# A change to a kernel

A Trainium2 kernel in raw Bass. Each change is traced through the code before it is run; then its result is given, and at the end why.

## The inputs

The reference program's inputs, by name, type and shape:

~~~text
x: float32 [6250, 128]
src: int32 [100000]
dst: int32 [100000]
edge_attr_32: float32 [100000, 32]
L0_gnn_l0_W0: float32 [128, 128]
L0_gnn_l0_b0: float32 [128]
L0_gnn_l0_W1: float32 [128, 128]
L0_gnn_l0_b1: float32 [128]
L0_gnn_l0_mbn_g: float32 [128]
L0_gnn_l0_mbn_b: float32 [128]
L0_gnn_l0_bn_g: float32 [128]
L0_gnn_l0_bn_b: float32 [128]
L0_gnn_l1_W0: float32 [128, 128]
L0_gnn_l1_b0: float32 [128]
L0_gnn_l1_W1: float32 [128, 128]
L0_gnn_l1_b1: float32 [128]
L0_gnn_l1_mbn_g: float32 [128]
L0_gnn_l1_mbn_b: float32 [128]
L0_gnn_l1_bn_g: float32 [128]
L0_gnn_l1_bn_b: float32 [128]
L1_gnn_W_self: float32 [4, 128, 128]
L1_gnn_W_neigh: float32 [4, 128, 128]
L1_gnn_bias: float32 [4, 128]
L2_gnn_W_message: float32 [128, 160]
L2_gnn_W_node: float32 [128, 128]
L2_gnn_W1: float32 [128, 256]
L2_gnn_b1: float32 [128]
L2_gnn_ln1_g: float32 [128]
L2_gnn_ln1_b: float32 [128]
L2_gnn_W2: float32 [128, 128]
L2_gnn_b2: float32 [128]
L2_gnn_ln2_g: float32 [128]
L2_gnn_ln2_b: float32 [128]
L2_gnn_ln_g: float32 [128]
L2_gnn_ln_b: float32 [128]
L3_gnn_W1: float32 [128, 128]
L3_gnn_b1: float32 [128]
L3_gnn_W2: float32 [128, 128]
L3_gnn_b2: float32 [128]
~~~

## The kernel

This version passes the check below. Parts that the changes do not touch are left out, as marked.

~~~python
from contextlib import ExitStack
import concourse.bass as bass
from concourse import mybir
F32 = mybir.dt.float32
F16 = mybir.dt.float16
BF16 = mybir.dt.bfloat16
F8 = mybir.dt.float8e4
I32 = mybir.dt.int32
ALU = mybir.AluOpType
ACT = mybir.ActivationFunctionType
AX = mybir.AxisListType.X
AXY = mybir.AxisListType.XY
P = 128
D = 128
N = 6250
E = 100000
DE = 32
# ... lines 18 to 24 left out
HALF = STRIP // 2
# ... lines 26 to 28 left out
NL = 2 * NT
# ... lines 30 to 64 left out
    def at(self, value):
        return self.base + value
# ... lines 67 to 74 left out
class Core:
# ... lines 76 to 82 left out
    def sem(self, name, fresh=False):
        if name not in self.sems and self.spare and not fresh:
            self.sems[name] = self.spare.pop()
        elif name not in self.sems:
# ... lines 87 to 99 left out
def set_constants(k, pool):
# ... lines 101 to 108 left out
    g.memset(k.gather[:, :, :], 1.0 / D).then_inc(fill.h, 1)
# ... lines 110 to 131 left out
def first_stage(k, x, src, dst, small):
    nc = k.nc
    NCHK = NSUP // 2
    with ExitStack() as own:
        def sb(name, shape, dt):
            return own.enter_context(nc.sbuf_tensor(name, shape, dt))
# ... lines 138 to 141 left out
        mv = sb("mv", [P, NL, 2], F32)
# ... lines 143 to 148 left out
        first = sb("first", [P, 1], F32)
# ... lines 150 to 165 left out
        seen = sb("seen", [P, 3], F32)
# ... lines 167 to 199 left out
        with nc.Block() as block:
            @block.sync
            def _(sp):
# ... lines 203 to 214 left out
                sp.sem_inc(row_in.h, 1)
# ... lines 216 to 233 left out
            def _(pool):
# ... lines 235 to 243 left out
                last = pool.to_reg(2 * E)
# ... lines 245 to 259 left out
            def _(dve):
                V = nc.vector
                done = [0]
                def link(ins):
                    done[0] += 1
                    ins.then_inc(chain.h, 1)
                    dve.wait_ge(chain.h, chain.at(done[0]))
                def moments(i):
                    a, b = XQ[i]
                    dve.wait_ge(x_in[i].h, x_in[i].at(32 if i == 3 else 16))
                    for n in range(a, b):
                        ins = V.bn_stats(stats[:, n, :], xn[:, n, :])
                    link(ins)
                    for n in range(a, b):
                        ins = V.bn_aggr(mv[:, n, :], stats[:, n, :])
                    ins.then_inc(stat_ok.h, 1)
# ... lines 276 to 281 left out
                def rests(i):
                    a, b = XQ[i]
                    dve.wait_ge(hi_ok.h, hi_ok.at(i + 1))
                    V.scalar_tensor_tensor(k.hs[:, a:b, 1, :], xn[:, a:b, :], 2.0 ** LN_SCALE, k.hs[:, a:b, 0, :],
                                           ALU.mult, ALU.subtract).then_inc(lo_ok.h, 1)
                def row_count(i):
# ... lines 288 to 293 left out
                    dve.sem_inc(counted.h, 1)
                    V.tensor_scalar(offi[:, i:i + 1], off[:, i:i + 1], float(E), 2.0, ALU.min, ALU.mult
                                    ).then_inc(offs_ok.h, 1)
                def windows(n):
# ... lines 298 to 309 left out
                    V.scalar_tensor_tensor(junk[at].rearrange("p g e -> p (g e)"),
                                           dl[at].rearrange("p g e -> p (g e)"), 0.5,
                                           ones[:, 0:1].to_broadcast([P, w * P]), ALU.is_lt, ALU.mult,
                                           accum_out=seen[:, n:n + 1]).then_inc(seen_ok.h, 1)
# ... lines 314 to 321 left out
                V.tensor_copy(first[:, :], di[:, 0:1]).then_inc(firsts_T.h, 1)
# ... lines 323 to 327 left out
                for i in range(NWG):
                    ins = V.scalar_tensor_tensor(junk[:, i, :], firsts[:, :], starts[:, i:i + 1],
# ... lines 330 to 351 left out
                for g in range(2):
                    ins = V.tensor_scalar(cdl[:, g, :], chunk[:, g, :, :].rearrange("q p i -> q (p i)"),
# ... lines 354 to 360 left out
                V.scalar_tensor_tensor(caway[:, :], caway[:, :], 0.5,
                                       ones[0:NCHK, 0:1].to_broadcast([NCHK, 8 * P]), ALU.is_lt, ALU.mult,
                                       accum_out=seen[0:NCHK, 2:3]).then_inc(seen_ok.h, 1)
# ... lines 364 to 376 left out
            def _(pe):
# ... lines 378 to 399 left out
                for n, (g0, g1) in enumerate(WHALF):
# ... lines 401 to 409 left out
                    if n == 1:
                        pe.wait_ge(seen_ok.h, seen_ok.at(3))
                        T.matmul(tot[:, 0:3], full[:, :], seen[:, :], start=True, stop=True).then_inc(summed.h, 1)
            @block.scalar
            def _(act):
                A = nc.scalar
# ... lines 416 to 437 left out
                def normal(i):
                    a, b = XQ[i]
                    act.wait_ge(inv_ok.h, inv_ok.at(i + 1))
                    act.wait_ge(x_T.h, x_T.at(-(-b // 4)))
                    for n in range(a, b):
                        A.activation(xn[:, n, :], xn[:, n, :], ACT.Relu, scale=rstd[:, n:n + 1],
                                     bias=shift[:, n:n + 1]).then_inc(y_ok.h, 1)
                    act.wait_ge(y_ok.h, y_ok.at(b))
                    A.activation(k.hs[:, a:b, 0, :], xn[:, a:b, :], ACT.Copy, scale=2.0 ** LN_SCALE
                                 ).then_inc(hi_ok.h, 1)
                def root(i):
# ... lines 449 to 451 left out
                    A.activation(rstd[:, a:b], mv[:, a:b, 1], ACT.Sqrt, bias=k.eps[:, 0:1]).then_inc(std_ok.h, 1)
# ... lines 453 to 469 left out
                for g in range(2):
                    for i in range(4):
                        ins = A.activation(
# ... lines 473 to 475 left out
                ins.then_inc(loc_out.h, 1)
# ... lines 477 to 495 left out
def build_tables(k):
    nc = k.nc
    with ExitStack() as own:
        def sb(name, shape, dt):
            return own.enter_context(nc.sbuf_tensor(name, shape, dt))
        def ps(name, shape, dt):
            return own.enter_context(nc.psum_tensor(name, shape, dt))
        S = sb("S", [P, 2, NBW, SRC_W], BF16)
# ... lines 504 to 518 left out
        with nc.Block() as block:
            @block.sync
            def _(sp):
                sp.wait_ge(set_ok.h, set_ok.at(2))
                sp.dma_start(k.table[:, :, NP // 2:TU].rearrange("b l u -> l b u"),
                             empty[:, :].unsqueeze(1).to_broadcast([P, NS, TU - NP // 2])).then_inc(empty_out.h, 16)
                units = stage[:, :, :, :].rearrange("p s b c -> p (s b c)").bitcast(F16).rearrange(
                    "p (s b u) -> p s b u", s=2, u=SU)
                for s in range(NU):
                    for u0, u1 in ((0, SU),) if s < NU - 1 else ((0, SU // 2), (SU // 2, SU)):
                        sp.wait_ge(moved.h, moved.at((2 * s + (1 if u1 < SU else 2)) * NQUAD))
                        sp.sem_inc(turn_sp.h, 1)
                        sp.dma_start(k.table[:, :, s * SU + u0:s * SU + u1].rearrange("b l u -> l b u"),
                                     units[:, s % 2, :, u0:u1]).then_inc(stored[s % 2].h, 16)
# ... lines 533 to 577 left out
            def _(act):
                A = nc.scalar
# ... lines 580 to 629 left out
def prepare(k, tbuf):
# ... lines 631 to 643 left out
    with ExitStack() as own:
        def sb(name, shape, dt):
            return own.enter_context(nc.sbuf_tensor(name, shape, dt))
# ... lines 647 to 653 left out
        with nc.Block() as block:
# ... lines 655 to 663 left out
            def _(pe):
# ... lines 665 to 673 left out
                for i, (raw, to) in enumerate(crossed):
                    T.matmul(k.bank[i][0:to.shape[0], 0:D], raw, k.W["up_m"], start=True, stop=True).then_inc(w_T.h, 1)
# ... lines 676 to 684 left out
            def _(act):
# ... lines 686 to 689 left out
                for i, (raw, to) in enumerate(crossed):
                    act.wait_ge(w_T.h, w_T.at(NJ + i + 1))
                    nc.scalar.activation(to, k.bank[i][0:to.shape[0], 0:D], ACT.Copy).then_inc(w_out.h, 1)
# ... lines 693 to 695 left out
                act.dma_start(k.C[:, :], k.factors[0:1, :].to_broadcast([P, NP])).then_inc(k.sem("c_in").h, 16)
            @block.vector
            def _(dve):
                V = nc.vector
                done = [0]
                def link(ins):
                    done[0] += 1
                    ins.then_inc(chain.h, 1)
                    dve.wait_ge(chain.h, chain.at(done[0]))
# ... lines 705 to 738 left out
def small_loads(k, w):
# ... lines 740 to 743 left out
    turned = [("msg", w["L2_gnn_W_message"][:, 0:D]), ("node", w["L2_gnn_W_node"]),
              ("up_h", w["L2_gnn_W1"][:, 0:D]), ("up_m", w["L2_gnn_W1"][:, D:2 * D]), ("down", w["L2_gnn_W2"])]
# ... lines 746 to 759 left out
    loads += [(k.raw_e[:, i * DE:(i + 1) * DE], w["L2_gnn_W_message"][:, D:D + DE], w_in) for i in range(3)]
    loads += [(k.W[name], a, w_in) for name, a in straight]
    loads.append((k.weights[3 * DE:3 * DE + 1, n, :], w["L2_gnn_b1"].rearrange("(a f) -> a f", a=1), w_in))
# ... lines 763 to 767 left out
def layer_norm(k, src, dst, squares, gain=None, shift=None, add=False):
# ... lines 769 to 773 left out
    def at(c):
        return slice(c * CH, (c + 1) * CH)
    def wave(w):
        return range(w * WCH, (w + 1) * WCH)
    with nc.Block() as block:
        @block.tensor
        def _(pe):
            def means(c):
                if c >= 2:
                    pe.wait_ge(centred.h, centred.at(c - 1))
                if add:
                    pe.wait_ge(added.h, added.at(c + 1))
                    pe.sem_inc(turn.h, 1)
# ... lines 787 to 800 left out
            for w in range(NW):
                pe.wait_ge(inverse.h, inverse.at(4 * w + 4))
                pe.wait_ge(moved.h, moved.at(w + 1))
                for c in wave(w):
                    if c >= 2:
                        pe.wait_ge(final.h, final.at(c - 1))
                    nc.tensor.matmul(k.bank[4 + c % 2][:, 0:CH], k.spread[:, c - w * WCH, :],
                                     k.parts[:, w, :], start=True, stop=True).then_inc(spread.h, 1)
        @block.vector
        def _(dve):
            V = nc.vector
            def centre(c):
                dve.wait_ge(mean.h, mean.at(c + 1))
                V.tensor_tensor(dst[:, at(c)], src[:, at(c)], k.bank[c % 2][:, 0:CH], ALU.subtract
# ... lines 815 to 833 left out
            for w in range(NW):
                dve.wait_ge(rooted.h, rooted.at(w + 1))
                root, hi = k.rstd[0:WCH, w, :], k.parts[0:WCH, w, :]
# ... lines 837 to 840 left out
                V.tensor_tensor(root, root, hi, ALU.subtract).then_inc(inverse.h, 1)
                dve.wait_ge(middle.h, middle.at(w + 1))
                V.tensor_tensor(k.parts[64:64 + WCH, w, :], root, k.middle[0:WCH, w, :], ALU.subtract
# ... lines 844 to 847 left out
        def _(act):
            A = nc.scalar
# ... lines 850 to 852 left out
            def shift_in(c):
                act.wait_ge(final.h, final.at(c + 1))
                A.activation(dst[:, at(c)], dst[:, at(c)], ACT.Identity, bias=shift)
# ... lines 856 to 865 left out
            def split(w):
# ... lines 867 to 869 left out
                A.activation(k.parts[32:32 + WCH, w, :], k.middle[0:WCH, w, :], ACT.Copy).then_inc(moved.h, 1)
# ... lines 871 to 878 left out
def product(k, terms, dst, func, bias, stats=False, tbuf=None):
    nc = k.nc
    summed, moved = k.sem("summed"), k.sem("moved")
    with nc.Block() as block:
# ... lines 883 to 897 left out
        def _(act):
            act.sem_inc(moved.h, 2)
# ... lines 900 to 904 left out
        def _(dve):
            if stats:
                for c in range(NCH):
                    n = CH if c < NCH - 1 else LASTCH
                    dve.wait_ge(moved.h, moved.at(2 + c + 1))
                    nc.vector.bn_stats(k.bn_stats[:, c, :], dst[:, c * CH:c * CH + n])
    k.advance(summed=NCH, moved=NCH + 2)
def batch_norm_relu(k, v, gain, shift):
    nc = k.nc
    stat, bn_root, bn_scaled = k.sem("bn_stat"), k.sem("bn_root"), k.sem("bn_scaled")
    st, mv = k.bn_stats, k.bn_mv
    with nc.Block() as block:
        @block.vector
        def _(dve):
            V = nc.vector
            V.bn_aggr(mv[:, 0:2], st[:, :, :].rearrange("p a b -> p (a b)")).then_inc(stat.h, 1)
            dve.wait_ge(bn_root.h, bn_root.at(1))
            V.reciprocal(mv[:, 3:4], mv[:, 2:3]).then_inc(stat.h, 1)
            dve.wait_ge(stat.h, stat.at(2))
            V.tensor_tensor(mv[:, 4:5], mv[:, 3:4], gain, ALU.mult).then_inc(stat.h, 1)
            dve.wait_ge(stat.h, stat.at(3))
            with dve.Fori(0, NU) as s:
                at = cols(s, STRIP)
                V.tensor_scalar(v[:, at], v[:, at], mv[:, 0:1], mv[:, 4:5], ALU.subtract, ALU.mult
                                ).then_inc(bn_scaled.h, 1)
        @block.scalar
        def _(act):
            act.wait_ge(stat.h, stat.at(1))
            nc.scalar.activation(mv[:, 2:3], mv[:, 1:2], ACT.Sqrt, bias=k.eps[:, 0:1]).then_inc(bn_root.h, 1)
            with act.Fori(0, NU) as s:
                act.wait_ge(bn_scaled.h, bn_scaled.at(s + 1))
                at = cols(s, STRIP)
                nc.scalar.activation(v[:, at], v[:, at], ACT.Relu, bias=shift)
# ... lines 938 to 940 left out
NSG = -(-NS // 4)
# ... lines 942 to 948 left out
    at = i % NBUF * 4 * SU
# ... lines 950 to 952 left out
def width(g):
    return min(4, NS - 4 * g)
def load_turned(k, sp, tbuf, g, h, n=4):
    for b in range(n):
        slot = h * 4 + b
        sp.dma_start_transpose(
            tbuf[:, slot * TU:(slot + 1) * TU].rearrange("p (j l) -> p j l", l=P),
            k.table[bass.ds(g * 4 + b, 1), :, :].rearrange("a l u -> (a l) u")
            ).then_inc(k.sem(f"table_in{slot}").h, 16)
# ... lines 962 to 964 left out
def turned_done(k):
    for h in range(2):
        for b in range(4):
            k.sem(f"table_in{h * 4 + b}").base += 16 * len([g for g in range(h, NSG, 2) if b < width(g)])
def split_and_pool(k, v, at, dst, factor, weight=None, own=None, load_factor=True, layer=None):
# ... lines 970 to 972 left out
def split_rows(k, v, over_src, at, weight, own, tbuf, keep):
# ... lines 974 to 984 left out
    with nc.Block() as block:
# ... lines 986 to 993 left out
        def _(dve):
# ... lines 995 to 997 left out
            for g in range(ng):
                w, rows = min(4, nb - 4 * g), nodes(4 * g)
                dve.wait_ge(hi_ok.h, hi_ok.at(g + 1))
                V.scalar_tensor_tensor(k.hs[0:rows, 4 * g:4 * g + w, 1, :],
                                       k.bank[g % 4][0:rows, 0:w * P].rearrange("p (a f) -> p a f", f=P), scale[0:rows],
                                       k.hs[0:rows, 4 * g:4 * g + w, 0, :], ALU.mult, ALU.subtract
# ... lines 1004 to 1027 left out
def pool_neighbours(k, dst, factor, own, tbuf, load_factor, v, layer, at_scale):
# ... lines 1029 to 1037 left out
    with nc.Block() as block:
        @block.sync
        def _(sp):
            def piece(s, i):
                sp.wait_ge(used.h, used.at(s * NH + i + 1))
                sp.sem_inc(turn.h, 1)
# ... lines 1044 to 1050 left out
        def _(pe):
            def self_product(s):
                for h in range(2):
                    pe.wait_ge(moved.h, moved.at(2 * s + h + 1))
                    pe.sem_inc(turn_pe.h, 1)
# ... lines 1056 to 1058 left out
            def strip(s):
                for i, (t, lo, hi) in enumerate(PIECES):
                    b = i % NBUF
                    pe.wait_ge(a_in[b].h, a_in[b].at(s * (16 * NH // NBUF) + 16 * (i // NBUF + 1)))
                    pe.sem_inc(turn_pe.h, 1)
                    counts = tbuf[:, b * 4 * SU:(b + 1) * 4 * SU].bitcast(F8)
                    for h in range(2):
                        if i == 0:
                            pe.wait_ge(acc_read.h, acc_read.at(s * 2 + h + 1))
                            pe.sem_inc(turn_pe.h, 1)
# ... lines 1069 to 1081 left out
                        elif i == NH - 1:
# ... lines 1083 to 1085 left out
            pe.sem_inc(used.h, NBUF)
# ... lines 1087 to 1089 left out
        def _(act):
            if load_factor:
                act.wait_ge(used.h, used.at(2 * NBUF))
                act.dma_start(k.C[:, :], k.factors[factor:factor + 1, :].to_broadcast([P, NP])).then_inc(fac_in.h, 16)
# ... lines 1094 to 1100 left out
        def _(dve):
            V = nc.vector
            scale = k.scales[:, 1, at_scale:at_scale + 1]
            dve.sem_inc(acc_read.h, 2)
            if layer is not None:
                dve.sem_inc(moved.h, 2)
# ... lines 1107 to 1110 left out
            with dve.Fori(0, NU) as s:
                for h in range(2):
# ... lines 1113 to 1117 left out
                    if factor is None:
                        ins = V.tensor_scalar(dst[:, at], acc[h][:, 0:HALF], scale, None, ALU.mult)
                    else:
                        ins = V.scalar_tensor_tensor(dst[:, at], acc[h][:, 0:HALF], scale, k.C[:, at], ALU.mult, ALU.mult)
                    ins.then_inc(acc_read.h, 1)
# ... lines 1123 to 1133 left out
def pool_sources(k, dst, tbuf, at_scale):
# ... lines 1135 to 1139 left out
    last = NSG - 1
    assert last % 2 == 0 and width(last) == 1
# ... lines 1142 to 1145 left out
    def target_factors(dve):
        V = nc.vector
        done = [0]
        def link(ins):
            done[0] += 1
            ins.then_inc(spot.h, 1)
            dve.wait_ge(spot.h, spot.at(done[0]))
# ... lines 1153 to 1171 left out
        k.spot_links = done[0]
    with nc.Block() as block:
# ... lines 1174 to 1186 left out
        def _(sp):
            def group(g, h, n):
                sp.wait_ge(used.h, used.at(g - 1))
                sp.sem_inc(turn.h, 1)
                load_turned(k, sp, tbuf, g, h, n)
            with sp.Fori(1, last // 2) as q:
                for h in range(2):
                    group(q * 2 + h, h, 4)
            group(last, 0, 1)
        @block.tensor
        def _(pe):
            def group(g, q, h, n):
                pe.wait_ge(acc_read.h, acc_read.at(g + 1))
                pe.sem_inc(turn_pe.h, 1)
                for b in range(n):
                    pe.wait_ge(a_in[h * 4 + b].h, a_in[h * 4 + b].at(q * 16 + 16))
                    pe.sem_inc(turn_pe.h, 1)
# ... lines 1204 to 1212 left out
            with pe.Fori(0, last // 2) as q:
                for h in range(2):
                    group(q * 2 + h, q, h, 4)
            group(last, last // 2, 0, 1)
        @block.vector
        def _(dve):
# ... lines 1219 to 1223 left out
            dve.sem_inc(acc_read.h, 2)
            target_factors(dve)
            with dve.Fori(0, last // 2) as q:
                for h in range(2):
                    group(q * 2 + h, h, 4)
            group(last, 0, 1)
# ... lines 1230 to 1235 left out
def pool_with_features(k, dst, tbuf, ea):
    nc = k.nc
    NEA = 3 * DE + 1
    with ExitStack() as own:
        def sb(name, shape, dt):
            return own.enter_context(nc.sbuf_tensor(name, shape, dt))
# ... lines 1242 to 1260 left out
        with nc.Block() as block:
            @block.sync
            def _(sp):
                for g in range(1, NSG):
                    if g >= 2:
                        sp.wait_ge(used.h, used.at(g - 1))
                        sp.sem_inc(turn.h, 1)
                    load_turned(k, sp, tbuf, g, g % 2, width(g))
            @block.tensor
            def _(pe):
# ... lines 1271 to 1296 left out
                for g in range(NSG):
                    n = width(g)
                    if g >= 2:
                        pe.wait_ge(acc_read.h, acc_read.at(g - 1))
                    for b in range(n):
                        slot = g % 2 * 4 + b
                        pe.wait_ge(a_in[slot].h, a_in[slot].at(g // 2 * 16 + 16))
# ... lines 1304 to 1315 left out
            def _(dve):
# ... lines 1317 to 1319 left out
                for g in range(NSG):
                    for s in range(NU):
                        for u in batches(g * NU + s):
                            if u >= 2:
                                dve.wait_ge(z_used.h, z_used.at(u - 1))
                            V.tensor_tensor(
                                Z[:, u % 2, :, :].rearrange("p n (c t) -> p n c t", t=2),
                                k.iota[:, 0:EWIN].rearrange("p (c t) -> p c t", t=2).unsqueeze(1
                                    ).to_broadcast([P, NZ, EWIN // 2, 2]),
                                locs[:, u * NZ:(u + 1) * NZ, :].unsqueeze(2).to_broadcast([P, NZ, EWIN // 2, 2]),
                                ALU.is_equal).then_inc(z_ok.h, 1)
                    n = width(g)
# ... lines 1332 to 1338 left out
            def _(pool):
# ... lines 1340 to 1342 left out
                for n in range(2 * NHALF):
                    b = n % 2
                    f = feat[:, b, :, :].rearrange("p c (i f) -> p (c i) f", f=DE)
                    hi, mid, lo = (eas[:, b, :, i * DE:(i + 1) * DE] for i in range(3))
# ... lines 1347 to 1349 left out
                    G.tensor_tensor(rest[:, :, :], f, hi, ALU.subtract).then_inc(rest_ok.h, 1)
                    pool.wait_ge(mid_ok.h, mid_ok.at(n + 1))
                    G.tensor_tensor(lo, rest[:, :, :], mid, ALU.subtract).then_inc(split.h, 1)
            @block.scalar
            def _(act):
                A = nc.scalar
# ... lines 1356 to 1404 left out
def overflow(k, table, gather_at, scatter_at, width, values=None, dst=None, factor=False,
# ... lines 1406 to 1408 left out
    sums = k.spill_sums if width == D else k.spill_sums_e
    tw = width if dst is not None else DE
    nrows = E if dst is None else NP
    NZERO = 16 * NS
    with ExitStack() as ctx:
        def sb(name, shape, dt):
            return ctx.enter_context(nc.sbuf_tensor(f"{name}{i}", shape, dt))
# ... lines 1416 to 1422 left out
        rows = sb("rows_g", [P, width], F32)
        old = sb("old", [P, width], F32)
        new = sb("new", [P, width], F32)
# ... lines 1426 to 1438 left out
        with nc.Block() as block:
            @block.sync
            def _(sp):
                n = spilled_edges(k, "sp", sp)
                with sp.If(n > 0):
# ... lines 1444 to 1455 left out
                    for b in range(NS):
                        if o_add.due(b - 1):
                            sp.wait_ge(o_add.h, o_add.at(b - 1))
                        sp.dma_start(turnb[:, b % 2, 0:width], sums[b * P:(b + 1) * P, :]).then_inc(o_back.h, 16)
                        sp.wait_ge(o_back.h, o_back.at(16 * (b + 1)))
                        sp.sem_inc(o_rows.h, 1)
# ... lines 1462 to 1466 left out
            def _(pool):
                n = spilled_edges(k, "pool", pool)
                with pool.If(n > 0):
# ... lines 1470 to 1475 left out
                    pool.sem_inc(o_col.h, 1)
                    with pool.Fori(0, COLS) as c:
                        pool.wait_ge(o_dve.h, o_dve.at(c * NV + 1))
                        pool.sem_inc(k.sem("turn_o").h, 1)
# ... lines 1480 to 1486 left out
                        pool.sem_inc(k.sem("turn_o").h, 1)
# ... lines 1488 to 1491 left out
                        pool.sem_inc(k.sem("turn_o").h, 1)
                        pool.sem_inc(o_col.h, 1)
            @block.vector
            def _(dve):
                n = spilled_edges(k, "dve", dve)
                with dve.If(n > 0):
# ... lines 1498 to 1500 left out
                    if dst is None:
                        V.memset(rows[:, tw:width], 1.0)
# ... lines 1503 to 1512 left out
                    with dve.Fori(0, COLS) as c:
# ... lines 1514 to 1531 left out
                        V.tensor_tensor(new[:, :], bank[3][:, 0:width], old[:, :], ALU.add).then_inc(o_dve.h, 1)
                    for b in range(NS):
                        dve.wait_ge(o_T.h, o_T.at(NKEEP + b + 1))
                        at = slice(b * P, (b + 1) * P)
                        t = bank[b % 2][0:width, 0:P]
                        if dst is None:
                            V.tensor_copy(k.A[0:width, at], t).then_inc(o_add.h, 1)
# ... lines 1539 to 1541 left out
                        elif own is not None:
# ... lines 1543 to 1545 left out
                    for c in range(NCH if layer is not None else 0):
                        at = slice(c * CH, (c + 1) * CH)
                        dve.wait_ge(o_summed.h, o_summed.at(c + 1))
                        if layer[2] is ACT.Relu:
# ... lines 1550 to 1559 left out
            def _(pe):
                n = spilled_edges(k, "pe", pe)
                with pe.If(n > 0):
# ... lines 1563 to 1569 left out
                    with pe.Fori(0, COLS) as c:
# ... lines 1571 to 1574 left out
                        T.matmul(bank[3][:, 0:width], same[:, :], rows[:, :], start=True, stop=True
                                 ).then_inc(o_pe.h, 1)
                    for b in range(NS):
# ... lines 1578 to 1580 left out
                        T.transpose(bank[b % 2][0:width, 0:P], turnb[:, b % 2, 0:width], k.idf[:, :]
# ... lines 1582 to 1603 left out
def elu_stage(k, sums, bias, dst, out=None):
# ... lines 1605 to 1608 left out
    rows = sums[:, :].rearrange("p (b f) -> p b f", f=D)
# ... lines 1610 to 1617 left out
    with nc.Block() as block:
# ... lines 1619 to 1636 left out
        def _(act):
            A = nc.scalar
            for s in range(NU):
                act.wait_ge(low.h, low.at(s + 1))
                A.activation(sums[:, strip(s)], sums[:, strip(s)], ACT.Relu, bias=bias)
# ... lines 1642 to 1674 left out
LAG_N1, LAG_D, LAG_N2, LAG_N3, LAG_Y, LAG_Z = 1, 2, 3, 4, 5, 6
def update_nodes(k, agg, w, weight, at_scale, tbuf):
    nc = k.nc
    A, C, H, W, vec = k.A, k.C, k.H, k.W, k.vec
    NIT = NSG + LAG_Z
    with ExitStack() as own:
        def sb(name, shape, dt):
            return own.enter_context(nc.sbuf_tensor(name, shape, dt))
        u1 = sb("u1", [P, 2, 512], F32)
        n1f = sb("n1f", [P, 2, 512], F32)
        u2 = sb("u2", [P, 3, 512], F32)
        y = sb("y_u", [P, 2, 512], F32)
        st = sb("st_u", [P, 16, 6], F32)
        mv = sb("mv_u", [P, 2, 16, 2], F32)
        rs = sb("rs_u", [P, 2, 16], F32)
        sh = sb("sh_u", [P, 2, 16], F32)
        rows = sb("rows_u", [P, 3, D], F32)
        line = sb("line_u", [1, 2, D], F32)
        mid = sb("mid_u", [1, 2, D], F32)
# ... lines 1694 to 1699 stand in the diff
        pe_Y, pe_Z, pe_G = k.sem("pe_Y"), k.sem("pe_Z"), k.sem("pe_G")
        act_std, act_U, act_n1, act_N1, act_D = (k.sem(n) for n in ("act_std", "act_U", "act_n1", "act_N1", "act_D"))
        act_n2, act_n3, act_y, act_Y, act_hi = (k.sem(n) for n in ("act_n2", "act_n3", "act_y", "act_Y", "act_hi"))
        dve_r, dve_X, dve_t, dve_x, dve_lo = (k.sem(n) for n in ("dve_r", "dve_X", "dve_t", "dve_x", "dve_lo"))
        dve_stats, chain, got = k.sem("dve_stats"), k.sem("u_chain"), k.sem("easum_in")
        links = [0]
        def live(g):
            return 0 <= g < NSG
        def at(g):
            return slice(g * 512, g * 512 + width(g) * P)
        def block_at(g, i):
            return slice(g * 512 + i * P, g * 512 + (i + 1) * P)
        with nc.Block() as block:
            @block.sync
            def _(sp):
                for i, name in enumerate(("L2_gnn_ln2_g", "L2_gnn_ln_g", "L2_gnn_ln_b")):
                    sp.dma_start(rows[:, i, :], w[name].rearrange("(a f) -> a f", a=1).to_broadcast([P, D])
                                 ).then_inc(small_in.h, 16)
                for i, name in enumerate(("L2_gnn_b2", "L2_gnn_ln2_b")):
                    sp.dma_start(line[:, i, :], w[name].rearrange("(a f) -> a f", a=1)).then_inc(small_in.h, 16)
                for i in range(NBUF):
                    load_piece(k, sp, tbuf, 0, i)
                sp.wait_ge(pe_U.h, pe_U.at(NSG))
                sp.dma_start(C[:, :], k.factors[2:3, :].to_broadcast([P, NP])).then_inc(k.sem("row_in").h, 16)
            @block.gpsimd
            def _(pool):
                nc.gpsimd.memset(mv[:, :, :, :], 1.0).then_inc(set_ok.h, 1)
                nc.gpsimd.memset(parts[:, :, :, :], 0.0).then_inc(set_ok.h, 1)
                nc.gpsimd.memset(ones[:, :], 1.0).then_inc(set_ok.h, 1)
            @block.tensor
            def _(pe):
                T = nc.tensor
                def products(bank, g, terms, first, stop_sem):
                    for i in range(width(g)):
                        for n, (v, weights) in enumerate(terms):
                            mm = T.matmul(bank[:, i * P:(i + 1) * P], v(g, i), weights, start=(first and n == 0),
                                          stop=(n == len(terms) - 1), skip_group_check=True)
                    mm.then_inc(stop_sem.h, 1)
                def turned(bank, g, v, sem):
                    for i in range(width(g)):
# ... lines 1740 to 1743 left out
                for it in range(NIT):
                    g = it
                    if live(g):
                        if g:
                            pe.wait_ge(act_U.h, act_U.at(g))
                        products(U, g, [(lambda g, i: H[:, block_at(g, i)], W["up_h"]),
                                        (lambda g, i: agg[:, block_at(g, i)], W["cross"]),
                                        (lambda g, i: C[0:3 * DE + 1, block_at(g, i)], W["cross_e"])], True, pe_U)
# ... lines 1752 to 1754 left out
                    g = it - LAG_D
                    if live(g):
                        pe.wait_ge(act_N1.h, act_N1.at(g + 1))
                        if g == 0:
                            pe.wait_ge(lines_ok.h, lines_ok.at(2))
                        else:
                            pe.wait_ge(act_D.h, act_D.at(g))
                        T.matmul(DN[:, 0:width(g) * P], ones[:, :], parts[:, 0, 0:width(g), :].rearrange("p a f -> p (a f)"),
# ... lines 1763 to 1766 left out
                        T.matmul(ND[:, 0:width(g) * P], ones[:, :], parts[:, 1, 0:width(g), :].rearrange("p a f -> p (a f)"),
# ... lines 1768 to 1770 left out
                    if live(g):
# ... lines 1772 to 1775 left out
                    g = it - LAG_N1
                    if live(g):
                        pe.wait_ge(act_n1.h, act_n1.at(g + 1))
                        if g:
                            pe.wait_ge(act_N1.h, act_N1.at(g))
                        turned(N1, g, lambda i: u1[:, g % 2, i * P:(i + 1) * P], pe_N1)
                    g = it - LAG_Y
                    if live(g):
                        pe.wait_ge(act_y.h, act_y.at(g + 1))
                        if g:
                            pe.wait_ge(act_Y.h, act_Y.at(g))
                        turned(TY, g, lambda i: y[:, g % 2, i * P:(i + 1) * P], pe_Y)
            @block.scalar
            def _(act):
                F = nc.scalar
                def normal(it, slot, g, src, dst, func, sem):
                    for i in range(width(g)):
                        n = 4 * slot + i
                        ins = F.activation(dst[:, i * P:(i + 1) * P], src[:, i * P:(i + 1) * P], func,
# ... lines 1795 to 1809 stand in the diff
                    g = it - LAG_Y
                    if live(g):
# ... lines 1812 to 1830 stand in the diff
                        act.wait_ge(pe_D.h, pe_D.at(g + 1))
                        if g >= 3:
                            act.wait_ge(dve_x.h, dve_x.at(g - 2))
                        F.activation(u2[:, g % 3, 0:n], DN[:, 0:n], ACT.Relu).then_inc(act_D.h, 1)
                    g = it - LAG_Z
                    if live(g):
                        n = width(g)
                        act.wait_ge(pe_Z.h, pe_Z.at(g + 1))
                        F.activation(k.hs[:, 4 * g:4 * g + n, 0, :], Z[:, 0:n * P].rearrange("p (a f) -> p a f", f=P),
                                     ACT.Copy, scale=k.scales[:, 0, at_scale:at_scale + 1]).then_inc(act_hi.h, 1)
                    g = it - LAG_N1
                    if live(g):
                        n = width(g) * P
                        act.wait_ge(pe_N1.h, pe_N1.at(g + 1))
                        if g >= 2:
                            act.wait_ge(pe_D.h, pe_D.at(g - 1))
                        F.activation(n1f[:, g % 2, 0:n], N1[:, 0:n], ACT.Identity, scale=vec(17), bias=vec(18)
                                     ).then_inc(act_N1.h, 1)
                    g = it - LAG_Y
                    if live(g):
                        act.wait_ge(pe_Y.h, pe_Y.at(g + 1))
                        F.activation(H[:, at(g)], TY[:, 0:width(g) * P], ACT.Copy).then_inc(act_Y.h, 1)
            @block.vector
            def _(dve):
                V = nc.vector
                def link(ins):
                    links[0] += 1
                    ins.then_inc(chain.h, 1)
                    dve.wait_ge(chain.h, chain.at(links[0]))
                def wide(n, g):
# ... lines 1861 to 1879 stand in the diff
                        m = it % 2
                        dve.wait_ge(act_std.h, act_std.at(it))
                        link(V.reciprocal(rs[:, m, :], rs[:, m, :]))
                        g = it - LAG_Y
                        if live(g):
                            n = width(g)
                            link(V.tensor_tensor(rs[:, m, 12:12 + n], rs[:, m, 12:12 + n], dinv[:, 4 * g:4 * g + n],
# ... lines 1887 to 1896 stand in the diff
                        link(V.tensor_tensor(blocks(u2[:, g % 3, :], g), blocks(u2[:, g % 3, :], g), wide(0, g), ALU.mult))
# ... lines 1898 to 1936 stand in the diff
                        dve.wait_ge(act_hi.h, act_hi.at(g + 1))
                        V.scalar_tensor_tensor(k.hs[:, 4 * g:4 * g + n, 1, :], blocks(Z, g),
                                               k.scales[:, 0, at_scale:at_scale + 1], k.hs[:, 4 * g:4 * g + n, 0, :],
                                               ALU.mult, ALU.subtract).then_inc(dve_lo.h, 1)
    g = NSG
    k.retire(u_small=80, u_set=3, u_lines=2, pe_X=g, pe_U=g, pe_N1=g, pe_D=g, pe_N=g, pe_Y=g, pe_Z=g, pe_G=1,
             act_std=NIT - 1, act_U=g, act_n1=g, act_N1=g, act_D=g, act_n2=g, act_n3=g, act_y=g, act_Y=g, act_hi=g,
             dve_r=NIT - 1, dve_X=g, dve_t=g, dve_x=g, dve_lo=g, dve_stats=NIT, u_chain=links[0])
def wait_back(k):
    back = k.sem("back")
    with k.nc.Block() as block:
        @block.sync
        def _(sp):
            sp.wait_ge(back.h, back.at(16))
def program(nc, w, out):
    with ExitStack() as ctx:
        k = Core(nc, ctx)
        def sb(name, shape, dt):
            return ctx.enter_context(nc.sbuf_tensor(name, shape, dt))
# ... lines 1956 to 1963 left out
        k.spread = sb("spread", [3 * 32, NCH, D], BF16)
        k.parts = sb("parts", [3 * 32, 2, CH], BF16)
# ... lines 1966 to 1976 left out
        k.spill_rows = nc.dram_tensor("spill_rows", [NP, D], F32).ap()
        k.spill_sums = nc.dram_tensor("spill_sums", [NP, D], F32).ap()
# ... lines 1979 to 1981 left out
        k.weights = sb("weights", [P, 20, D], F32)
        k.vectors = sb("vectors", [P, 32], F32)
        k.raw = sb("raw", [P, 5, D], F32)
        k.raw_e = sb("raw_e", [P, 3 * DE], F32)
        k.rows = sb("rows", [26, D], F32)
# ... lines 1987 to 1989 left out
        k.own_scaled = sb("own_scaled", [P, D], F32)
# ... lines 1991 to 2001 left out
        k.bn_stats = sb("bn_stats", [P, NCH, 6], F32)
# ... lines 2003 to 2012 left out
        k.A, k.H = (sb(n, [P, NP], F32) for n in "AH")
        A, B, C, H, W, vec = k.A, k.B, k.C, k.H, k.W, k.vec
# ... lines 2015 to 2018 left out
        def dense(l, first_buffer=None):
            v0 = 6 * l
            product(k, [(W["ab"[l] + "0"], B)], B, ACT.Identity, vec(v0), stats=True, tbuf=first_buffer)
            batch_norm_relu(k, B, vec(v0 + 1), vec(v0 + 2))
            product(k, [(W["ab"[l] + "1"], B)], H, ACT.Identity, vec(v0 + 3), stats=True)
            batch_norm_relu(k, H, vec(v0 + 4), vec(v0 + 5))
        overflow(k, k.spill_rows, k.spill_dst, k.spill_src, D, H, B, True, ready=True)
# ... lines 2026 to 2029 left out
        overflow(k, k.spill_rows, k.spill_dst, k.spill_src, D, H, B, True)
        dense(1)
        wait_back(k)
        layer_norm(k, A, H, B, add=True)
        for l in range(4):
            layer = (W[f"self{l}"], W[f"neigh{l}"], ACT.Relu if l < 3 else ACT.Identity, vec(12 + l))
            split_and_pool(k, H, 2 + l, B, 1, weight=layer[1], load_factor=(l == 0),
                           layer=(layer[0], layer[2], layer[3]))
            overflow(k, k.spill_rows, k.spill_src, k.spill_dst, D, H, B, True, kept=k.h_kept, layer=layer)
        layer_norm(k, A, H, B, add=True)
        load_ea(k, C)
        split_and_pool(k, H, 0, B, None, load_factor=False)
        overflow(k, k.spill_rows, k.spill_src, k.spill_dst, D, H, B)
        for l in range(2):
# ... lines 2044 to 2050 left out
            overflow(k, k.spill_rows, k.spill_src, k.spill_dst, D, H, B, own=H, times=weight)
# ... lines 2052 to 2061 left out
def kernel(**inputs):
# ... lines 2063 to 2072 left out
    out = nc.dram_tensor("out_0_dram", (N, D), _mybir.dt.float32, kind="ExternalOutput").ap()
# ... lines 2074 to 2076 left out
~~~

## The check

Each version is built for the chip and then run in the instruction-level simulator with its race detector on. The run must end, and the outputs must be finite and agree with the reference within bounds. A version can fail by a data race, a semaphore race, a deadlock, NaN or inf, wrong values, a read of memory that it has not written, or a refusal by the build. The simulator fills memory that was never written with NaN and refuses most reads of bytes that still belong to an earlier tile. The race detector takes semaphore waits and drains, with what follows from them, as order. Queue order serves between TensorE's matmuls and transposes, except in the row-tile case below; on another engine it does not order a compute instruction's write after an earlier compute instruction's read, whatever the distance. It also counts as data races, when nothing orders them, two engines on one PSUM bank and 32-partition quadrant, reads included; two matmuls from different row tiles of one tiling mode into one bank and quadrant; and two Pool instructions in which different Q7 cores both read or both write the same 16 partitions, the cores being counted from each operand's start partition. A wait on an engine's compute instruction covers its earlier compute instructions. Most reads of SBUF or PSUM bytes last written under another tensor's name are refused, padding included.

## Change 1, to the kernel above

~~~diff
--- before.py
+++ after.py
@@ -1694,6 +1694,7 @@
         parts = sb("parts_u", [96, 2, 4, D], BF16)
         ones = sb("ones_u", [96, P], BF16)
         dinv = sb("dinv_u", [P, NS], F32)
+        seen = sb("seen_u", [P, 1], F32)
         XT, U, N1, DN, ND, TY, Z, DG = k.bank
         small_in, set_ok, lines_ok = k.sem("u_small"), k.sem("u_set"), k.sem("u_lines")
         pe_X, pe_U, pe_N1, pe_D, pe_N = k.sem("pe_X"), k.sem("pe_U"), k.sem("pe_N1"), k.sem("pe_D"), k.sem("pe_N")
@@ -1795,15 +1796,26 @@
                                            scale=rs[:, it % 2, n:n + 1], bias=sh[:, it % 2, n:n + 1])
                     ins.then_inc(sem.h, 1)
                 act.wait_ge(set_ok.h, set_ok.at(3))
-                act.wait_ge(small_in.h, small_in.at(80))
-                for i in range(2):
-                    act.wait_ge(lines_ok.h, lines_ok.at(i + 1))
                 for it in range(NIT):
                     if it:
                         act.wait_ge(dve_stats.h, dve_stats.at(it))
                         F.activation(rs[:, it % 2, :], mv[:, (it - 1) % 2, :, 1], ACT.Sqrt, bias=k.eps[:, 0:1]
                                      ).then_inc(act_std.h, 1)
+                    g = it
+                    if live(g):
+                        n = width(g) * P
+                        act.wait_ge(pe_U.h, pe_U.at(g + 1))
+                        if g >= 2:
+                            act.wait_ge(pe_N1.h, pe_N1.at(g - 1))
+                        F.activation(u1[:, g % 2, 0:n], U[:, 0:n], ACT.Relu).then_inc(act_U.h, 1)
+                    if it:
                         act.wait_ge(dve_r.h, dve_r.at(it))
+                    g = it - LAG_N2
+                    if live(g):
+                        normal(it, 1, g, u2[:, g % 3, :], u2[:, g % 3, :], ACT.Identity, act_n2)
+                    g = it - LAG_N3
+                    if live(g):
+                        normal(it, 2, g, u2[:, g % 3, :], u2[:, g % 3, :], ACT.Identity, act_n3)
                     g = it - LAG_N1
                     if live(g):
                         normal(it, 0, g, u1[:, g % 2, :], u1[:, g % 2, :], ACT.Identity, act_n1)
@@ -1812,19 +1824,6 @@
                         if g >= 2:
                             act.wait_ge(pe_Y.h, pe_Y.at(g - 1))
                         normal(it, 3, g, A[:, at(g)], y[:, g % 2, :], ACT.Relu, act_y)
-                    g = it - LAG_N2
-                    if live(g):
-                        normal(it, 1, g, u2[:, g % 3, :], u2[:, g % 3, :], ACT.Identity, act_n2)
-                    g = it - LAG_N3
-                    if live(g):
-                        normal(it, 2, g, u2[:, g % 3, :], u2[:, g % 3, :], ACT.Identity, act_n3)
-                    g = it
-                    if live(g):
-                        n = width(g) * P
-                        act.wait_ge(pe_U.h, pe_U.at(g + 1))
-                        if g >= 2:
-                            act.wait_ge(pe_N1.h, pe_N1.at(g - 1))
-                        F.activation(u1[:, g % 2, 0:n], U[:, 0:n], ACT.Relu).then_inc(act_U.h, 1)
                     g = it - LAG_D
                     if live(g):
                         n = width(g) * P
@@ -1861,19 +1860,28 @@
                     return rows[:, n, :].unsqueeze(1).to_broadcast([P, width(g), D])
                 def blocks(v, g):
                     return v[:, 0:width(g) * P].rearrange("p (a f) -> p a f", f=D)
-                dve.wait_ge(small_in.h, small_in.at(80))
                 dve.wait_ge(set_ok.h, set_ok.at(3))
                 V.tensor_scalar(k.own_scaled[:, :], weight, k.scales[:, 0, at_scale:at_scale + 1], None, ALU.mult)
                 dve.wait_ge(pe_G.h, pe_G.at(1))
                 V.tensor_copy(dinv[:, :], DG[:, 0:NS])
-                for i in range(2):
-                    first, second, third = (parts[32 * n:32 * n + 1, i, :, :] for n in range(3))
-                    line4, mid4 = (v[:, i, :].unsqueeze(1).to_broadcast([1, 4, D]) for v in (line, mid))
-                    link(V.tensor_copy(first, line4))
-                    link(V.tensor_tensor(mid[:, i, :], line[:, i, :], first[:, 0, :], ALU.subtract))
-                    link(V.tensor_copy(second, mid4))
-                    link(V.tensor_copy(line[:, i, :], second[:, 0, :]))
-                    V.tensor_tensor(third, mid4, line4, ALU.subtract).then_inc(lines_ok.h, 1)
+                def bias_parts():
+                    for i in range(2):
+                        first, second, third = (parts[32 * n:32 * n + 1, i, :, :] for n in range(3))
+                        line4, mid4 = (v[:, i, :].unsqueeze(1).to_broadcast([1, 4, D]) for v in (line, mid))
+                        link(V.tensor_copy(first, line4))
+                        link(V.tensor_tensor(mid[:, i, :], line[:, i, :], first[:, 0, :], ALU.subtract))
+                        link(V.tensor_copy(second, mid4))
+                        link(V.tensor_copy(line[:, i, :], second[:, 0, :]))
+                        V.tensor_tensor(third, mid4, line4, ALU.subtract).then_inc(lines_ok.h, 1)
+                def moments(it, items):
+                    for slot, g, v in items:
+                        for i in range(width(g)):
+                            ins = V.bn_stats(st[:, 4 * slot + i, :], v[:, i * P:(i + 1) * P])
+                    if items:
+                        link(ins)
+                        for slot, g, v in items:
+                            for i in range(width(g)):
+                                V.bn_aggr(mv[:, it % 2, 4 * slot + i, :], st[:, 4 * slot + i, :])
                 for it in range(NIT):
                     done = []
                     if it:
@@ -1887,10 +1895,17 @@
                                                  ALU.mult))
                         V.scalar_tensor_tensor(sh[:, m, :], mv[:, (it - 1) % 2, :, 0], -1.0, rs[:, m, :],
                                                ALU.mult, ALU.mult).then_inc(dve_r.h, 1)
+                    if it == 0:
+                        dve.wait_ge(small_in.h, small_in.at(80))
                     g = it
                     if live(g):
                         dve.wait_ge(pe_X.h, pe_X.at(g + 1))
                         V.tensor_tensor(blocks(A[:, at(g)], g), blocks(XT, g), wide(2, g), ALU.add).then_inc(dve_X.h, 1)
+                        dve.wait_ge(act_U.h, act_U.at(g + 1))
+                        moments(it, [(0, g, u1[:, g % 2, :])])
+                    if it == 0:
+                        bias_parts()
+                    late = []
                     g = it - LAG_N2
                     if live(g):
                         dve.wait_ge(act_n2.h, act_n2.at(g + 1))
@@ -1898,39 +1913,26 @@
                         dve.wait_ge(pe_N.h, pe_N.at(g + 1))
                         V.tensor_tensor(blocks(u2[:, g % 3, :], g), blocks(u2[:, g % 3, :], g), blocks(ND, g), ALU.add
                                         ).then_inc(dve_t.h, 1)
-                        done.append((2, g, u2[:, g % 3, :]))
+                        late.append((2, g, u2[:, g % 3, :]))
+                    g = it - LAG_D
+                    if live(g):
+                        dve.wait_ge(act_D.h, act_D.at(g + 1))
+                        moments(it, [(1, g, u2[:, g % 3, :])])
                     g = it - LAG_N3
                     if live(g):
                         dve.wait_ge(act_n3.h, act_n3.at(g + 1))
                         link(V.tensor_tensor(blocks(u2[:, g % 3, :], g), blocks(u2[:, g % 3, :], g), wide(1, g), ALU.mult))
                         V.tensor_tensor(A[:, at(g)], A[:, at(g)], u2[:, g % 3, 0:width(g) * P], ALU.add
                                         ).then_inc(dve_x.h, 1)
-                        done.append((3, g, A[:, at(g)]))
-                    g = it
-                    if live(g):
-                        dve.wait_ge(act_U.h, act_U.at(g + 1))
-                        done.append((0, g, u1[:, g % 2, :]))
-                    g = it - LAG_D
-                    if live(g):
-                        dve.wait_ge(act_D.h, act_D.at(g + 1))
-                        done.append((1, g, u2[:, g % 3, :]))
+                        late.append((3, g, A[:, at(g)]))
                     g = it - LAG_N2
                     if live(g):
                         dve.wait_ge(dve_t.h, dve_t.at(g + 1))
                     g = it - LAG_N3
                     if live(g):
                         dve.wait_ge(dve_x.h, dve_x.at(g + 1))
-                    for slot, g, v in done:
-                        for i in range(width(g)):
-                            ins = V.bn_stats(st[:, 4 * slot + i, :], v[:, i * P:(i + 1) * P])
-                    if done:
-                        link(ins)
-                        for slot, g, v in done:
-                            for i in range(width(g)):
-                                ins = V.bn_aggr(mv[:, it % 2, 4 * slot + i, :], st[:, 4 * slot + i, :])
-                        ins.then_inc(dve_stats.h, 1)
-                    else:
-                        dve.sem_inc(dve_stats.h, 1)
+                    moments(it, late)
+                    V.tensor_copy(seen[:, 0:1], mv[:, it % 2, 0, 0:1]).then_inc(dve_stats.h, 1)
                     g = it - LAG_Z
                     if live(g):
                         n = width(g)
~~~

### Trace

1. The diff, hunk by hunk.
 - Hunk 1 adds `seen_u`, [P,1] F32.
 - Hunk 2 (ACT) drops the `small_in` and `lines_ok` waits. It moves the U relu to just after `act_std`, before the `dve_r` wait, and puts normals N2 and N3 before N1 and Y.
 - Hunk 3 removes the old places of those ACT blocks.
 - Hunk 4 (DVE) moves the `small_in` wait later, wraps the bias splitting as `bias_parts()`, and adds `moments()` over `st` and `mv`.
 - Hunk 5 puts `small_in`, the slot 0 moments and `bias_parts()` into the loop body.
 - Hunk 6 takes slot 1 moments after `act_D` and slots 2 and 3 in `late`. It replaces both ways of raising `dve_stats` with `V.tensor_copy(seen[:, 0:1], mv[:, it % 2, 0, 0:1]).then_inc(dve_stats.h, 1)`.

2. Are the removed ACT waits needed? The ACT block reads U, DN, Z, N1, TY, u1, u2, A, mv, rs, sh, vectors, eps and scales. It never reads `rows`, `line`, `mid` or `parts`. PE, the reader of `parts`, still has `lines_ok.at(2)` at g == 0 of LAG_D, which is it=2. Five DMAs give 80 on `small_in`. DVE waits for 80 before `wide(2, g)` first reads rows and before `bias_parts()` reads line. Both removed waits have no reader left behind them.

3. `bias_parts()` runs at it=0. Each producer is linked before its consumer: first, mid, second, line. The final subtract raises `lines_ok`, twice in all, matching `u_lines=2`. The Pool memset of `parts` is covered by `set_ok.at(3)` ahead of it. `u_chain=links[0]` counts the extra links, since it is read after tracing.

4. Can the new order deadlock? At it=0 ACT needs `pe_U.at(1)`; PE's U product at g=0 has no `act_U` wait. DVE needs `pe_X.at(1)`, then `act_U.at(1)`, then does the bias parts. PE asks for the lines only at it=2.
 Middle trip it=6: ACT gives std, then U for g=6 after `pe_U.at(7)` and `pe_N1.at(5)`; group 4 was turned at PE it=5. PE reaches U at it=6 on `act_U.at(6)`, from ACT it=5. DVE gives `dve_r` before it asks for `act_U.at(7)`, and ACT gives act_U before it asks for `dve_r`.
 `act_D` for g=4 wants `dve_x.at(2)`, group 1, which DVE did at it=5. So DVE's wait on `act_D` before its N3 work closes no cycle. At it=18 only the Z group 12 is live, and `act_std` and `dve_r` still alternate. The hidden PE lines 1752 to 1754 and 1763 to 1775 cannot be checked.

5. Is u1 overwritten too early? At it=2 ACT writes u1[0], formerly group 0. `dve_stats.at(2)` covers DVE's bn_stats of it=0. `pe_N1.at(1)` covers PE's transposes, which themselves followed `act_n1.at(1)`, the in-place normal at it=1. At it=1 the relu goes to u1[1], and the following N1 normal works on u1[0]. That normal's input was written by ACT at it=0. DVE waited on `act_U.at(1)` and then released `dve_r.at(1)`, so the read is ordered.

6. rs and sh were formerly protected by act_U standing after the normals. Does anything still order ACT's sqrt at it after its own reads of rs[it%2] at it-2? ACT waits for `dve_stats.at(it)`, raised by DVE in it-1. In it-1 DVE waited on `act_std.at(it-1)`, an ACT instruction later than every normal of it-2. A wait covers earlier instructions, so that holds, also for it=14 to 18 where U is dead. The DVE write of sh at it follows `act_std.at(it)`. Both are ordered.

7. u2 rotates over three slots. At it=4, N2 is group 1 in u2[1], D is group 2 in u2[2], and N3 is group 0 in u2[0]. The N2 add is closed by the wait on `dve_t.at(2)` before `moments(it, late)`, and the A update by `dve_x.at(1)`. Slot 1 stats follow `act_D.at(3)`. ACT's next normal of that group needs `dve_r.at(5)`, which is after these stats. No overlap remains.

8. st and mv reuse. bn_stats at it rewrites st slots that bn_aggr read at it-1; `link(V.reciprocal(...))` stands between for every it from 1. For mv[it%2], ACT's sqrt at it-1 read it and DVE waited for `act_std`; the sh instruction at it-1 read it and the same reciprocal link covers it. The bn_aggr instructions carry no increment now, but a wait on the tensor_copy's increment covers them for ACT and for later DVE work.

9. The copy itself is a new read of mv. What stands between the bn_aggr that writes `mv[:, it % 2, 0, :]` and this copy? `moments` ends in
 `V.bn_aggr(mv[:, it % 2, 4 * slot + i, :], st[:, 4 * slot + i, :])`
 with no link after it.
 - it=0: slot 0 aggr, then `bias_parts()` with eight links. Each `chain` wait covers the aggr, so the copy is ordered.
 - it=1: u1 group 1 gives four bn_stats, a link, then four bn_aggr into mv[:,1,0..3]. `bias_parts()` is not called. LAG_D gives g=-1, N2 gives -2, N3 gives -3, all dead. `late` is empty, so `moments(it, [])` emits nothing. The copy then reads mv[:,1,0,0] with no wait after the aggr of i=0.
 - it=2: D group 0 is live and its bn_stats link covers the slot 0 aggr. The same holds through it=12.
 - it=13 on: slot 0 is not rewritten; earlier links cover the old value.

10. Does queue order close it=1? Three bn_aggr instructions separate the two. The Trainium skill's VectorE page says the DRAIN does not make a same-engine read-after-write safe, and that a semaphore or one intervening DVE op removed the measured staleness. The copied value would thus probably be right on silicon, and `seen` is never read. The check takes waits and drains as order, and grants queue order to TensorE only. By that rule the bn_aggr write and copy read of mv[:,1,0,0] are unordered on every schedule. What leaves doubt is whether the detector credits the three instructions between them.

11. Operands of the copy: SBUF F32 [P,1] to [P,1], both starting at partition 0, legal. The first read of mv is backed by the memset and the aggr. `seen` is rewritten each trip, with the reciprocal link between writes. The growth is small.

12. Weighing: order, rotation and counts hold in the printed lines. The one open pair is the VectorE write and read of mv at it=1, which no semaphore separates. The forecast is a data race reported there, with some chance that the distance is accepted.

Verdict before the run: it fails with a data race (chance of passing: 36 in 100).

### Result

The version failed with a data race.

~~~text
RaceCondition: Single-core race (core 0)
READ(mv_u) without proper synchronization with prior op WRITE(mv_u) which is DVE instruction #1036, but this READ is only synchronized with DVE instructions through #1035.
Prior Instruction I-23868 : DVE BNStatsAggregate wait:S[u_chain]>=11 out=[dt.float32@mv_u_set+32:[[64, 128], [1, 2]]] in=[dt.float32@st_u_set:[[96, 128], [1, 6]]] 
Current Instruction I-23872 : DVE TensorCopy out=[dt.float32@seen_u_set:[[1, 128], [1, 1]]] in=[dt.float32@mv_u_set+32:[[64, 128], [1, 1]]]  update:S[dve_stats]++1
~~~

## Trying a fix

Step 9 found this pair: DVE #1036, waiting for `u_chain` at 11, is the first aggregate into `mv_u` at offset 32, and the `TensorCopy` into `seen_u` is covered only through #1035. A repair must put a wait or an explicit drain after the aggregates; placing it in `moments` serves every call.

~~~diff
--- before.py
+++ after.py
@@ -1882,5 +1882,6 @@
                         for slot, g, v in items:
                             for i in range(width(g)):
-                                V.bn_aggr(mv[:, it % 2, 4 * slot + i, :], st[:, 4 * slot + i, :])
+                                ins = V.bn_aggr(mv[:, it % 2, 4 * slot + i, :], st[:, 4 * slot + i, :])
+                        link(ins)
                 for it in range(NIT):
                     done = []
~~~

The last aggregate of each batch now raises `u_chain`, and DVE waits for it before the copy, which covers all aggregates of the batch. `links[0]` counts the additions, so `u_chain=links[0]` stays right, and `dve_stats` still rises once per trip. The wait needs only earlier DVE work, so it closes no cycle. The remaining risk is a second race that the first one hid, perhaps against left-out PE lines; the printed order suggests none. Chance of passing: 87 in 100.

The patched version passed the check.

The run confirms that a wait after each aggregate batch closes the fault for the check, with no second report; the patched version was not run on a chip. The change's new order stays. The patch adds more order than needed: among the printed slot 0 batches, only the one at `it` = 1 lacked a later link before the copy reads slot 0. Elsewhere the copy does not need the new `link(ins)`, as in `moments(it, late)`, whose slots 2 and 3 it never reads. The try's "must" holds only while the copy stays, and then for a wait or an explicit drain: without the copy, the last aggregate could raise `dve_stats` itself, as before the change.

## Why change 1 failed

The deciding rule is the check's: waits and drains count as order, and queue order serves only TensorE. Before the change no copy read `mv` here. The last `bn_aggr` raised `dve_stats`, which ACT waited for, and the next trip's `link(V.reciprocal(...))` stood before DVE's own read.

A stale value in this copy would change no output, because `seen` is never read. The VectorE page of the Trainium skill says the DRAIN does not make such a read safe, but also that one intervening Vector instruction removed the measured staleness. Three stand here. The failing version was not run on a chip.

On a chip. Only the checker objects to this; by the code and the pages no harm to the result on a chip follows (not run).

The trace in hindsight. The forecast was right, and by the real cause: steps 9 and 10 decided it and hold.

The result settles step 10's doubt: distance on the Vector queue earns no order. Step 4 left hidden TensorE lines open; the patched version, which changes only `moments()`, passed with the same ACT order.

To carry over. When a change adds an instruction that reads what an earlier one on the same engine wrote, as when a semaphore increment moves to a new Vector reader, look for a wait or a drain between the two on every trip (only TensorE may rest on queue order in the check), above all trips where the conditional blocks that happen to supply one are dead.
